# A change to a kernel

A Trainium2 kernel in raw Bass. Each change is traced through the code before it is run; then its result is given, and at the end why.

## The inputs

From the reference program:

~~~python
kernel_name = 'mk_gnn_ffn_d1_gnn_r8_321a0a'
~~~

The reference program's inputs, by name, type and shape:

~~~text
x: float32 [6250, 512]
src: int32 [106250]
dst: int32 [106250]
L0_gnn_W_self: float32 [512, 512]
L0_gnn_b_self: float32 [512]
L0_gnn_W_neigh: float32 [512, 512]
L0_gnn_gamma: float32 [512]
L0_gnn_beta: float32 [512]
L0_gnn_alpha: float32 []
L0_ffn_gate_weight: float32 [16, 512]
L0_ffn_w1: float32 [16, 256, 512]
L0_ffn_w2: float32 [16, 512, 256]
~~~

## The kernel

This version passes the check below. Parts that the changes do not touch are left out, as marked.

~~~python
import concourse.bass as bass
from concourse import mybir
from contextlib import ExitStack
P = 128
N, D, EXPERTS, FF = 6250, 512, 16, 256
EDGES = 106250
CHUNKS = D // P
TILES = -(-N // P)
TAIL = N - (TILES - 1) * P
HALF = 4
PARTS = -(-TILES // HALF)
UNROLL = 2 * HALF
# ... lines 13 to 15 left out
GROUPS = -(-EDGES // GE_EDGES)
GROUP_CHUNKS = -(-GROUPS // P)
STEPS = GROUPS + TILES
GRING = 4
# ... lines 20 to 25 left out
TILE_FIELD = 64
ZBITS = 18
LIST_AT = (2, 5, 10, 14)
HELD = 14
SUMS = 8
LIST_TILES = 16
SELF_AT = (17, 19, 21, 23, 25)
SLOTS = -(-2 * N // P) + EXPERTS
RING = 6
BY_PE = (0, 1, 2, 3, 4, 5)
# ... lines 36 to 39 left out
BLOCKS = -(-TILES // BLOCK)
# ... lines 41 to 60 left out
class Count:
    def __init__(self, eng, sem, start):
        self.eng, self.sem, self.start, self.n = eng, sem, start, 0
    def link(self, ins):
        ins.then_inc(self.sem, 1)
        self.n += 1
        self.eng.wait_ge(self.sem, self.start + self.n)
# ... lines 68 to 71 left out
def rows_of(i):
    return TAIL if i == TILES - 1 else P
def build(nc, x, src, dst, w_self, b_self, w_neigh, gamma, beta, alpha, gate_t, w1_t, w2_t, out):
    f32, f16, bf16, i32 = mybir.dt.float32, mybir.dt.float16, mybir.dt.bfloat16, mybir.dt.int32
# ... lines 76 to 78 left out
    ds = bass.ds
    ctx = ExitStack()
    with ctx:
        def sem(name):
            return ctx.enter_context(nc.semaphore(name))
        def sems(name, n):
            return [sem(f"{name}{i}") for i in range(n)]
        def sb(name, shape, dt=f32):
            return ctx.enter_context(nc.sbuf_tensor(name, shape, dt))
        table = nc.dram_tensor("table", [N, 2 * D], f16).ap()
        x1_d = nc.dram_tensor("x1_d", [TILES * P, D], f32).ap()
        x2_d = nc.dram_tensor("x2_d", [1 + N, 2 * D], f16).ap()
        w1s_d = nc.dram_tensor("w1s_d", [EXPERTS * P, 2 * CHUNKS * FF], f16).ap()
        max_d = nc.dram_tensor("max_d", [1, P], f32).ap()
        spare = nc.dram_tensor("spare", [16 * GRING, 2 * D], f16).ap()
        slots = sb("slots", [P, TILES, D])
        slots16 = slots[:, :, :].bitcast(f16)
        xt = slots16.rearrange("p t (a c n) -> p t a c n", a=2, c=CHUNKS)
        wparts = sb("wparts", [P, 2, 2, CHUNKS, D], f16)
        wsp, wnp = wparts[:, 0, :, :, :], wparts[:, 1, :, :, :]
        gwp = sb("gwp", [P, 2, CHUNKS, EXPERTS], f16)
        gammab = sb("gammab", [P, D])
        betab = sb("betab", [P, D])
        alphab = sb("alphab", [P, 1])
        alpha_less = sb("alpha_less", [P, 1])
        ident = sb("ident", [P, P])
        identh = sb("identh", [P, P], f16)
        identb = sb("identb", [P, P], bf16)
        ones = sb("ones", [P, P])
        before = sb("before", [P, EXPERTS + 1])
        before16 = sb("before16", [P, P], bf16)
        ones16 = sb("ones16", [P, P], bf16)
        onesh = sb("onesh", [P, 1], f16)
        shift = sb("shift", [EXPERTS, EXPERTS + 1])
        iota_row = sb("iota_row", [P, P])
        iota_p = sb("iota_p", [P, GROUP_CHUNKS])
        pick = sb("pick", [P, EXPERTS])
# ... lines 116 to 122 stand in the diff
        nmr = sb("nmr", [P, TILES])
        inv = sb("inv", [P, TILES])
        first = sb("first", [P, TILES, EXPERTS], bf16)
        second = sb("second", [P, TILES, EXPERTS], bf16)
        top = sb("top", [P, 2, TILES])
# ... lines 128 to 141 left out
        def cut(words, start=None):
            if start is not None:
                place[0] = start
            a = place[0]
            place[0] += words
            assert place[0] <= WORK, place[0]
            return work[:, a:a + words]
# ... lines 149 to 164 left out
        mixw = sb("mixw", [P, 2, TILES, EXPERTS])
# ... lines 166 to 196 left out
        flatw = mixw[:, :, :, :].rearrange("p k t e -> p (k t e)")
# ... lines 198 to 208 left out
        w1 = cut(CHUNKS * EXPERTS * FF, 0).bitcast(f16).rearrange("p (e c a n) -> p e c a n", e=EXPERTS, c=CHUNKS, a=2)
        hid = cut(RING * FF, CHUNKS * EXPERTS * FF).rearrange("p (b n) -> p b n", b=RING)
        old = wparts[:, :, :, :, :].rearrange("p w a c n -> p (w a c n)")
        lists_at = [0]
        def cut_o(words):
            lists_at[0] += words
            assert lists_at[0] <= RING * D
            return old[:, 2 * (lists_at[0] - words):2 * lists_at[0]].bitcast(f32)
# ... lines 217 to 219 left out
        posi, hii, loi = (per_pick(cut_o(2 * TILES).bitcast(i32)) for _ in range(3))
# ... lines 221 to 225 left out
        x2t = old[:, RING * 2 * D:RING * 2 * D + 4 * D].rearrange("p (b a c n) -> p b a c n", b=2, a=2, c=CHUNKS)
        xft = old[:, 0:RING * 2 * D].rearrange("p (b a c n) -> p b a c n", b=RING, a=2, c=CHUNKS)
        xf = slots16[:, TILES - HELD:TILES - SUMS, :]
        sums = slots[:, TILES - SUMS:TILES, :].rearrange("p t (h f) -> p (t h) f", f=FF)
        idx2 = betab[:, 2 * SLOTS:3 * SLOTS].bitcast(i32)
        expk = betab[0:1, SLOTS:2 * SLOTS].bitcast(i32)
        es = sb("es", [P, 8])
        block_at = sb("block_at", [P, BLOCKS])
        steps49 = sb("steps49", [EXPERTS, TILES])
# ... lines 235 to 252 stand in the diff
        draft = ps[:, DRAFT_AT, :]
        def bank16(b, dt=f16):
            return ps[:, b, :].bitcast(dt)
        s_const, s_edge, s_pad = sem("s_const"), sem("s_edge"), sem("s_pad")
        s_wn, s_w = sem("s_wn"), sem("s_w")
        a_mv = sem("a_mv")
        a_x, a_st = sems("a_x", UNROLL), sems("a_st", HALF)
        a_stat, a_xs, a_t, a_hi, a_lo, a_mm, a_zhi, a_z = [sem(f"a_{n}") for n in ("stat", "xs", "t", "hi", "lo", "mm", "zhi", "z")]
        b_cmp, b_cnt, b_later, b_jb, b_hit, b_fin, b_idx, b_rel, b_row, b_done = [
            sem(f"b_{n}") for n in ("cmp", "cnt", "later", "jb", "hit", "fin", "idx", "rel", "row", "done")]
        w_max, w_tr, w_diag, w_bc, w_scale, w_hi, w_lo = [sem(f"w_{n}") for n in
                                                          ("max", "tr", "diag", "bc", "scale", "hi", "lo")]
        v_max, v_all, v_hi, v_split, v_st, v_ld, v_w1 = [sem(f"v_{n}") for n in ("max", "all", "hi", "split", "st", "ld", "w1")]
        c_g = sems("c_g", GRING)
        c_step, c_away, c_hot, c_ev, c_mm, c_self = [sem(f"c_{n}") for n in ("step", "away", "hot", "ev", "mm", "self")]
        d_x, d_st = sems("d_res", 2), sems("d_st", 2)
        d_x1, d_x2, d_t2, d_xt = [sem(f"d_{n}") for n in ("x1", "x2", "t2", "xt")]
        d_lg, d_mask, d_pos, d_x2st, d_zero = [sem(f"d_{n}") for n in ("lg", "mask", "pos", "x2st", "zero")]
        i_row, i_lo, i_low, i_map, i_met, i_turn, i_idx = [sem(f"i_{n}") for n in ("row", "lo", "low", "map", "met", "turn", "idx")]
        i_free, i_gap = sem("i_free"), sem("i_gap")
        e_cnt, e_n, e_base, e_reach, e_list, e_done = [sem(f"e_{n}") for n in ("cnt", "n", "base", "reach", "list", "done")]
        f_x, f_g = sems("f_x", RING), sems("f_g", RING)
        f_zero, f_t, f_xt, f_mm, f_pre, f_hid, f_acc = [sem(f"f_{n}") for n in ("zero", "t", "xt", "mm", "pre", "hid", "acc")]
        g_w2 = sems("g_w2", 4)
        g_sum, g_diag, g_y, g_ys, g_rep, g_yst = [sem(f"g_{n}") for n in
                                                               ("sum", "diag", "y", "ys", "rep", "yst")]
# ... lines 279 to 284 stand in the diff
                body(it, UNROLL, P)
            body(ROUNDS, 1, TAIL)
        LAST = PARTS - 1
        def steps(eng, body):
            for it in range(PARTS):
                body(it, BODY, True)
            with eng.Fori(PARTS, LATE // BODY) as it:
# ... lines 292 to 295 left out
        def chunks16(a, rows):
            return a.rearrange("p (a c n) -> p a c n", a=2, c=CHUNKS)[:, :, :, 0:rows]
        block = ctx.enter_context(nc.Block())
        @block.sync
        def _(sp):
# ... lines 301 to 304 left out
            def load_x(i):
                r = rows_of(i)
# ... lines 307 to 336 left out
            def load_res(it, b, rows=P):
# ... lines 338 to 340 left out
                sp.dma_start(xl[0:rows, b % 2, :], x[ds((HALF * it + b) * P, rows), :]).then_inc(d_x[b % 2], 16)
            def load_w1(it, b):
                j = HALF * it + b
                sp.wait_ge(v_max, j + 1)
                sp.dma_start(stage[:, :, :].rearrange("p c n -> p (c n)"), w1_t[ds(j * P, P), :]).then_inc(v_ld, 16)
            def store_x1(it, b, rows=P):
                sp.wait_ge(d_x1, HALF * it + b + 1)
                sp.dma_start(x1_d[ds((HALF * it + b) * P, rows), :], xl[0:rows, b % 2, :]).then_inc(d_st[b % 2], 16)
            def load_split(it, b):
# ... lines 350 to 352 left out
                sp.dma_start(stage[:, :, :].rearrange("p c n -> p (c n)"), w1_t[ds((j - SPLIT_AT) * P, P), :]).then_inc(v_ld, 16)
            def store_split(it, b):
# ... lines 355 to 357 left out
                sp.dma_start(w1s_d[ds((j - SPLIT_AT) * P, P), :], halved[:, :, :, :].rearrange("p c a n -> p (c a n)")).then_inc(v_st, 16)
            def store_x2(it, b, rows=P):
# ... lines 360 to 364 left out
                sp.dma_start(x2_d[ds(j * P + 1, rows), :].unsqueeze(1), slots16[0:rows, ds(j, 1), :]).then_inc(d_x2st, 16)
# ... lines 366 to 385 left out
            with sp.Fori(0, EXPERTS // HALF) as it:
# ... lines 387 to 390 left out
            sp.dma_start(wall[:, :], max_d.to_broadcast([P, P])).then_inc(v_all, 16)
            gnn(EXPERTS // HALF)
            with sp.Fori(SPLIT_AT // HALF, (SPLIT_AT + EXPERTS) // HALF) as it:
                gnn(it, split=True)
            with sp.Fori((SPLIT_AT + EXPERTS) // HALF, LAST - 1) as it:
# ... lines 396 to 405 left out
            store_x1(LAST, 0, TAIL)
            store_x2(LAST, 0, TAIL)
            for b in range(2):
                sp.wait_ge(d_st[b], 16 * (1 + len(range(b, TILES, 2))))
            for e in (9, 10, 11, 14):
# ... lines 411 to 441 stand in the diff
                    sp.wait_ge(g_x, ready(i))
                    sp.dma_start(out[ds(i * P, rows), :], slots[0:rows, ds(i, 1), :]).then_inc(g_out, 16)
            rounds(sp, store_out)
            sp.wait_ge(g_out, 16 * TILES)
        @block.gpsimd
        def _(pool):
            ln = Count(pool, p_link, 0)
# ... lines 449 to 451 left out
            pool.memset(ones[:, :], 1.0)
            ln.link(pool.memset(ones16[:, :], 1.0))
            pool.memset(mv[:, :, :], 1.0)
            pool.iota(iota_row[:, :], pattern=[[1, P]], base=0, channel_multiplier=0, **loose)
            pool.iota(iota_p[:, :], pattern=[[P, GROUP_CHUNKS]], base=0, channel_multiplier=1, **loose)
            ln.link(pool.affine_select(out=ident[:, :], in_=ones[:, :], compare_op=ALU.is_equal, fill=0.0, base=0,
                                       pattern=[[-1, P]], channel_multiplier=1))
            pool.iota(bounds[:, :], pattern=[[P, TILES - 1]], base=P, channel_multiplier=0, **loose)
            pool.iota(kvals[:, :], pattern=[[1, STEPS]], base=0, channel_multiplier=0, **loose).then_inc(s_const, 1)
            pool.iota(token_less[:, :].rearrange("p t -> p t"), pattern=[[-P, TILES]], base=-1, channel_multiplier=-1, **loose)
            pool.memset(onesh[:, :], 1.0)
            pool.memset(zero[:, :], 0.0)
            pool.memset(top[:, :, :], 0.0)
            pool.memset(first[:, :, :], 0.0)
            pool.memset(second[:, :, :], 0.0)
            pool.iota(pick[:, :], pattern=[[-1, EXPERTS]], base=EXPERTS, channel_multiplier=0, **loose)
            pool.iota(token[:, :].rearrange("p (b t) -> p b t", b=BLOCKS), pattern=[[0, BLOCKS], [P, BLOCK]], base=1,
                      channel_multiplier=1, **loose)
# ... lines 470 to 474 left out
            pool.affine_select(out=before[:, :], in_=ones[:, 0:EXPERTS + 1], compare_op=ALU.is_gt, fill=0.0, base=0,
                               pattern=[[1, EXPERTS + 1]], channel_multiplier=-1)
            pool.affine_select(out=before16[:, :], in_=ones16[:, :], compare_op=ALU.is_gt, fill=0.0, base=0,
                               pattern=[[1, P]], channel_multiplier=-1)
            pool.affine_select(out=shift[:, :], in_=ones[0:EXPERTS, 0:EXPERTS + 1], compare_op=ALU.is_equal, fill=0.0,
                               base=-1, pattern=[[1, EXPERTS + 1]], channel_multiplier=-1).then_inc(s_const, 1)
# ... lines 481 to 501 left out
            for to, what in ((ws[:, :, :], w_self.rearrange("(c p) n -> p c n", p=P)),
                             (gw[:, :, :], gate_t.rearrange("(c p) n -> p c n", p=P)),
                             (bself[:, :], b_self.to_broadcast([P, D])), (alphab[:, :], alpha.to_broadcast([P, 1])),
                             (gammab[:, :], gamma.to_broadcast([P, D])), (betab[:, :], beta.to_broadcast([P, D]))):
                pool.dma_start(to, what).then_inc(s_w, 16)
            pool.wait_ge(s_const, 2)
            for n, s in enumerate(c_g):
# ... lines 509 to 518 left out
            for g in range(GROUPS):
                if g >= GRING:
                    at = pool.value_load(finrow[0:1, g - GRING:g - GRING + 1], min_val=HOTS + 1, max_val=HOTS + STEPS)
                    pool.wait_ge(c_step, at)
                    pool.nop(nofuse=True)
                for w in range(GT):
                    t = GT * g + w
                    pool.indirect_dma_start(
                        out=gath[:, g % GRING, w, :], out_offset=None, in_=table[:, :],
                        in_offset=bass.IndirectOffsetOnAxis(ap=idx_all[:, t:t + 1], axis=0)).then_inc(c_g[g % GRING], 16)
            pool.wait_ge(d_zero, 16)
# ... lines 530 to 535 stand in the diff
                    if b in BY_PE:
                        pool.wait_ge(f_t, len(BY_PE) * it + BY_PE.index(b) + 1)
                    else:
                        pool.wait_ge(f_x[b], 16 * it)
# ... lines 540 to 552 stand in the diff
            act.dma_start(wn[:, :, :], w_neigh.rearrange("(c p) n -> p c n", p=P)).then_inc(s_wn, 16)
            def normal(i):
                r, b = rows_of(i), i % UNROLL
                act.wait_ge(a_stat, i // HALF + 1)
                if i >= HALF:
# ... lines 558 to 560 left out
            def turned_high(i):
                r = rows_of(i)
# ... lines 563 to 565 left out
                act.copy(xt[:, i, 0, :, 0:r], ps[:, i % 2, :].rearrange("p (c n) -> p c n", c=CHUNKS)[:, :, 0:r]
                         ).then_inc(a_hi, 1)
            def neigh_high(i):
                r = rows_of(i)
# ... lines 570 to 572 left out
                act.activation(tb[0:r, i % HALF, 0:D], ps[0:r, 2 + i % 2, :], ACT.Copy, scale=2.0 ** -ZBITS).then_inc(a_zhi, 1)
# ... lines 574 to 604 left out
            def take_self(i):
                rows = rows_of(i)
                act.wait_ge(c_mm, i + 1)
                act.activation(slots[0:rows, i, :], ps[0:rows, 5 + i % 2, :], ACT.Copy,
                               scale=wscale[0:rows, 5:6]).then_inc(c_self, 1)
            def take_turned(i):
# ... lines 611 to 614 left out
                act.copy(x2t[:, i % 2, :, :, 0:r], chunks16(bank16(TURN_AT), r)).then_inc(d_xt, 1)
# ... lines 616 to 643 left out
            def lows(first, last):
                gaps(first)
                gaps(first + 1)
                for n in range(first, last):
# ... lines 648 to 658 left out
            lows(first_picks, len(picks))
            act.wait_ge(d_x2st, 16 * (1 + TILES))
            for i in range(TILES - SUMS, TILES):
                cleared = act.copy(slots[:, i, :], zero[:, :])
            cleared.then_inc(f_zero, 1)
# ... lines 664 to 671 stand in the diff
                act.activation(hid[:, b, :], hid[:, b, :], ACT.Silu, scale=wscale[:, 7:8]).then_inc(f_hid, 1)
            def evict(it, b):
                n = BY_PE.index(b)
                act.wait_ge(f_t, len(BY_PE) * (it + 1) + n + 1)
                act.wait_ge(f_mm, RING * it + b + 1)
                act.copy(xft[:, b, :, :, :], chunks16(bank16(6 + n % 2), P)).then_inc(f_xt, 1)
            act.activation(es[:, 6:7], wscale[:, 7:8], ACT.Silu)
            def slots_of(it, last=False):
                for b in range(RING):
                    for t in AHEAD_OF[b]:
                        if t < RING:
                            evict(it, t)
                        elif not last:
                            evict(it + 1, t - RING)
                    hidden(it, b)
            evict(0, 0)
            evict(0, 1)
# ... lines 689 to 702 stand in the diff
            pe.sem_inc(c_step, HOTS)
            pe.sem_inc(f_mm, RING)
            pe.sem_inc(f_t, len(BY_PE))
            def powers(n, cols, bank, turns):
                most(n, cols, bank, turns)
                spread(n, bank, turns)
            def most(n, cols, bank, turns):
                pe.wait_ge(w_max, turns)
                pe.transpose(ps[0:n, bank, 0:P], cols, ident[:, :]).then_inc(w_tr, 1)
            def spread(n, bank, turns):
                pe.wait_ge(w_diag, turns)
                pe.matmul(ps[:, bank, 256:256 + 2 * n], ones[0:n, :], wpow[0:n, 4:4 + 2 * n], start=True, stop=True).then_inc(w_bc, 1)
# ... lines 715 to 722 left out
            def count_passed():
                pe.wait_ge(b_cmp, 1)
                for c in range(GROUP_CHUNKS):
                    last = pe.matmul(ps[0:NJ, 6, 0:1], passed[:, c, :], ones[:, 0:1], start=c == 0,
# ... lines 727 to 732 left out
            def tiles_of_steps():
                pe.wait_ge(b_later, 1)
                pe.matmul(ps[:, 7, 0:STEPS], ones[0:NJ, :], later[0:NJ, :], start=True, stop=True).then_inc(b_jb, 1)
# ... lines 736 to 742 left out
            def ends():
# ... lines 744 to 746 left out
                pe.matmul(ps[0:1, 4, 256:256 + NJ], turnat[0:NJ, :], ident[0:NJ, 0:NJ], start=True, stop=True).then_inc(b_row, 1)
# ... lines 748 to 777 left out
            def side(i):
                rows = rows_of(i)
                pe.wait_ge(c_self, i + 1)
                to = ps[0:rows, 5 + i % 2, :]
                split_mm(to, lambda a, c: xt[:, i, a, c, 0:rows], lambda w, c: wsp[:, w, c, :], CHUNKS).then_inc(c_mm, 1)
# ... lines 783 to 791 left out
            def step(it, s):
                k = BODY * it + s
                both = pe.value_load(steprow[0:1, ds(k, 1)], min_val=TILE_FIELD * 2 * GRING + 1,
                                     max_val=TILE_FIELD * (GROUPS - 1 + 2 * GRING) + TILES)
# ... lines 796 to 826 left out
            def place(n):
                count = BATCH[n][1]
                wide = count * EXPERTS
                to = ps[:, POS_AT[n], 0:wide]
                pe.wait_ge(d_mask, n + 1)
                pe.matmul(to, before16[:, :], mask[:, 0:count, :].rearrange("p b e -> p (b e)"), start=True, stop=False)
                if n:
                    pe.matmul(to, ones16[:, :], totals[:, n - 1, :].unsqueeze(1).to_broadcast([P, count, EXPERTS]),
# ... lines 835 to 849 left out
                        place(0)
            steps(pe, body)
            gate(TILES - 2)
            turn_x2(TILES - 1)
            gate(TILES - 1)
# ... lines 855 to 861 stand in the diff
            pe.matmul(ps[:, 4, :], zero16[:, 0:P], zero16[:, 0:D], start=True, stop=True, skip_group_check=True)
            pe.wait_ge(i_low, 2 * len(LOW_ACT[0]))
            for turn_no, n in enumerate(MAP_ORDER):
                pe.wait_ge(i_lo, turn_no + 1)
                if any(j % TILES in LOW_ACT[1] for j in range(n * MAPPED, (n + 1) * MAPPED)):
                    pe.wait_ge(i_low, 2 * sum(len(tiles) for tiles in LOW_ACT))
                for j in range(n * MAPPED, (n + 1) * MAPPED):
                    block = j % TILES // BLOCK
                    last = pe.matmul(ps[:, 4, block * SLOTS:(block + 1) * SLOTS], hots_lo[:, j, :], hots_hi[:, j, 0:SLOTS],
# ... lines 871 to 873 left out
            pe.wait_ge(e_done, 1)
            def hidden(it, b):
                k = RING * it + b
                e = pe.value_load(expk[0:1, ds(k, 1)], min_val=0, max_val=EXPERTS - 1)
                if b in BY_PE:
                    pe.wait_ge(f_xt, len(BY_PE) * (it + 1) + BY_PE.index(b) + 1)
                else:
                    pe.wait_ge(f_x[b], 16 * (it + 1))
                pe.wait_ge(f_pre, k + 1)
                for c in range(CHUNKS):
                    both, high = w1[:, ds(e, 1), c, :, :], w1[:, ds(e, 1), c, 0, :]
                    pe.matmul(ps[:, HBANK + b, :].rearrange("p (u a n) -> p u a n", u=1, a=2), xft[:, b, 0, c, :], both,
                              start=c == 0, stop=c == CHUNKS - 1, skip_group_check=True)
                    last = pe.matmul(ps[:, HBANK + b, FF:2 * FF].unsqueeze(1), xft[:, b, 1, c, :], high,
                                     start=False, stop=c == CHUNKS - 1, skip_group_check=True)
                last.then_inc(f_mm, 1)
            def turn(it, b):
                n = BY_PE.index(b)
                pe.wait_ge(f_g[b], 16 * (it + 1))
                pe.wait_ge(f_xt, len(BY_PE) * (it + 1) + n - 1)
                for j in range(2 * CHUNKS):
                    last = pe.transpose(bank16(6 + n % 2)[:, j * P:(j + 1) * P], xf[:, b, j * P:(j + 1) * P], identh[:, :])
                last.then_inc(f_t, 1)
            def slots_of(it, last=False):
                for b in range(RING):
                    hidden(it, b)
                    for t in AHEAD_OF[b]:
                        if t < RING:
                            turn(it, t)
                        elif not last:
                            turn(it + 1, t - RING)
            turn(0, 0)
            turn(0, 1)
# ... lines 907 to 942 stand in the diff
            rounds(pe, mix)
        @block.vector
        def _(dve):
            dve.sem_inc(g_x, CREDIT)
# ... lines 947 to 950 left out
            dve.sem_inc(f_acc, RING)
            dve.sem_inc(f_pre, RING)
            dve.sem_inc(f_xt, len(BY_PE))
            ln = Count(dve, v_link, 0)
# ... lines 955 to 957 left out
            def rstd_chain(ln, scale):
                v, g, f = var[:, 0:1], guess[:, 0:1], fix[:, 0:1]
                ln.link(dve.tensor_scalar(g.bitcast(i32), v.bitcast(i32), -0.5, float(MAGIC), ALU.mult, ALU.add))
                for times_three in (3.0, 12.0):
                    ln.link(dve.tensor_scalar(f, g, g, v, ALU.mult, ALU.mult))
                    ln.link(dve.scalar_tensor_tensor(g, f, times_three, g, ALU.subtract, ALU.mult))
                ln.link(dve.tensor_scalar(f, g, g, v, ALU.mult, ALU.mult))
                ln.link(dve.tensor_scalar(f, f, -0.5 * scale / 16 ** 3, 1.5 * scale / 16, ALU.mult, ALU.add))
                ln.link(dve.tensor_tensor(g, f, g, ALU.mult))
            def powers(n, bank, to, turns):
# ... lines 968 to 976 left out
                dve.tensor_scalar(w[:, 4 + n:4 + 2 * n], ident[0:n, 0:n], w[:, 1:2], None, ALU.mult).then_inc(w_diag, 1)
# ... lines 978 to 980 left out
            def passed_tiles():
# ... lines 982 to 988 left out
                dve.tensor_tensor(passed[:, :, :], bounds[:, :].unsqueeze(1).to_broadcast([P, GROUP_CHUNKS, NJ]),
                                  most[:, :].unsqueeze(2).to_broadcast([P, GROUP_CHUNKS, NJ]), ALU.is_gt).then_inc(b_cmp, 1)
# ... lines 991 to 1013 left out
            def distances():
                dve.memset(negd[:, STEPS * GT:(STEPS + 3) * GT], 0.0)
                dve.wait_ge(b_rel, 2)
                dve.scalar_tensor_tensor(negd[:, 0:STEPS * GT].rearrange("p (k w) -> p w k", w=GT),
                                         jall[:, :].unsqueeze(1).to_broadcast([P, GT, STEPS]), float(P),
                                         ps[:, 4:4 + GT, 0:STEPS], ALU.mult, ALU.subtract).then_inc(b_fin, 1)
            def end_rows():
                dve.wait_ge(b_row, 1)
                dve.tensor_scalar(finrow[0:1, :], ps[0:1, 4, 0:GROUP_CHUNKS * P], float(HOTS), None, ALU.add)
                dve.tensor_scalar(turnrow[0:1, 0:NJ], ps[0:1, 4, 256:256 + NJ], float(HOTS + 1), None, ALU.add).then_inc(b_done, 1)
# ... lines 1024 to 1038 left out
            def turned_low(i):
                r = rows_of(i)
                dve.wait_ge(a_hi, i + 1)
                dve.tensor_tensor(xt[:, i, 1, :, 0:r], ps[:, i % 2, :].rearrange("p (c n) -> p c n", c=CHUNKS)[:, :, 0:r],
                                  xt[:, i, 0, :, 0:r], ALU.subtract).then_inc(a_lo, 1)
            def neigh_low(i):
                r = rows_of(i)
                dve.wait_ge(a_zhi, i + 1)
                dve.scalar_tensor_tensor(tb[0:r, i % HALF, D:2 * D], ps[0:r, 2 + i % 2, :], 2.0 ** -ZBITS, tb[0:r, i % HALF, 0:D],
                                         ALU.mult, ALU.subtract).then_inc(a_z, 1)
# ... lines 1049 to 1057 left out
            def self_low():
                dve.wait_ge(w_hi, CHUNKS + 1)
                dve.scalar_tensor_tensor(wsp[:, 1, :, :], ws[:, :, :], wscale[:, 1:2], wsp[:, 0, :, :], ALU.mult, ALU.subtract)
                dve.scalar_tensor_tensor(gwp[:, 1, :, :], gw[:, :, :], wscale[:, 2:3], gwp[:, 0, :, :],
                                         ALU.mult, ALU.subtract).then_inc(w_lo, 1)
# ... lines 1063 to 1075 left out
            for c in range(CHUNKS):
                dve.wait_ge(w_hi, c + 1)
                dve.scalar_tensor_tensor(wnp[:, 1, c, :], wn[:, c, :], wscale[:, 0:1], wnp[:, 0, c, :],
                                         ALU.mult, ALU.subtract).then_inc(w_lo, 1)
# ... lines 1080 to 1102 left out
            def gnn(it, b, rows=P, maxima=False, split=False, tail=False, closing=False):
# ... lines 1104 to 1138 left out
                dve.scalar_tensor_tensor(x1, x1, up1, u, ALU.mult, ALU.add).then_inc(d_x1, 1)
# ... lines 1140 to 1144 left out
                dve.tensor_tensor(lo, u1, hi, ALU.subtract).then_inc(d_x2, 1)
# ... lines 1146 to 1201 left out
            def route(n):
                t0, tiles = BATCH[n]
                rows = P
# ... lines 1205 to 1208 left out
                wide = lambda a: a.unsqueeze(2).to_broadcast([rows, tiles, EXPERTS])
# ... lines 1210 to 1242 left out
                dve.nop(nofuse=True).then_inc(d_mask, 1)
            def rows_to(n):
# ... lines 1245 to 1247 left out
                for k, pickd in enumerate((first, second)):
                    ln.link(dve.tensor_tensor(prod[:, m, :], ps[:, POS_AT[n], 0:tiles * EXPERTS].rearrange("p (b e) -> p b e", b=tiles),
                                              pickd[:, at, :], ALU.mult))
                    ln.link(dve.tensor_reduce(posf[:, k, at], prod[:, m, :], X, ALU.add))
# ... lines 1252 to 1258 left out
            def lows(tiles):
                for t in tiles:
                    for k in range(2):
                        dve.tensor_scalar(hots_lo[:, k * TILES + t, :], iota16[:, :], lof[:, k, t:t + 1], token[:, t:t + 1],
                                          ALU.is_equal, ALU.mult)
            ln = Count(dve, v_link, count)
# ... lines 1265 to 1270 left out
            lows(range(LOW_ACT[0].stop, BATCH[0][1]))
            route(1)
            rows_to(1)
            E1 = EXPERTS + 1
            dve.wait_ge(e_cnt, 1)
# ... lines 1276 to 1282 stand in the diff
            ln.link(dve.tensor_copy(kslot, ps[:, 3, 0:EXPERTS]))
            dve.tensor_copy(es[0:E1, 2:3], ps[0:E1, 3, 64:65])
            ln.link(dve.tensor_scalar(hif[:, :, TILES - 1], hif[:, :, TILES - 1], nowhere[:, 0:1], None, ALU.add))
            for k, pickd in enumerate((first, second)):
                ln.link(dve.tensor_tensor(picked, pickd[:, :, :], kslot.unsqueeze(1).to_broadcast([P, TILES, EXPERTS]), ALU.mult))
                ln.link(dve.tensor_reduce(kb[:, k, :], picked, X, ALU.add))
            ln.link(dve.tensor_tensor(hi16, hif, kb, ALU.add))
            dve.tensor_scalar(reach[:, :], iota_row[0:E1, 0:SLOTS], es[0:E1, 2:3], None, ALU.is_ge).then_inc(e_reach, 1)
            flat_hi = hi16.rearrange("p k t -> p (k t)")
            for n in MAP_ORDER:
                some = slice(n * MAPPED, (n + 1) * MAPPED)
                dve.tensor_tensor(hots_hi[:, some, 0:SLOTS], iota16[:, 0:SLOTS].unsqueeze(1).to_broadcast([P, MAPPED, SLOTS]),
                                  flat_hi[:, some].unsqueeze(2).to_broadcast([P, MAPPED, SLOTS]), ALU.is_equal).then_inc(i_lo, 1)
            dve.wait_ge(i_map, 1)
            found = ps[:, 4, 0:BLOCKS * SLOTS].rearrange("p (b s) -> p b s", b=BLOCKS)
            rows = prod.rearrange("p t e -> p (t e)")[:, 0:BLOCKS * SLOTS].rearrange("p (b s) -> p b s", b=BLOCKS)
            ln.link(dve.scalar_tensor_tensor(rows, found, 0.0, block_at[:, :].unsqueeze(2).to_broadcast([P, BLOCKS, SLOTS]),
                                             ALU.is_gt, ALU.mult))
            ln.link(dve.tensor_tensor(rows, rows, found, ALU.add))
# ... lines 1302 to 1310 stand in the diff
            dve.tensor_tensor(top[:, 1, :], top[:, 1, :], top[:, 0, :], ALU.mult).then_inc(g_soft, 1)
            count += ln.n
            def gather(it, b):
                k = RING * it + b
                e = dve.value_load(expk[0:1, ds(k, 1)], min_val=0, max_val=EXPERTS - 1)
                dve.wait_ge(f_acc, RING + k)
                dve.wait_ge(f_hid, k + 1)
                dve.tensor_tensor(sums[:, ds(e, 1), :], sums[:, ds(e, 1), :], hid[:, b:b + 1, :], ALU.add).then_inc(f_acc, 1)
            dve.wait_ge(e_done, 1)
            dve.wait_ge(f_zero, 1)
            def halves(it, b):
                k = RING * it + b
                dve.wait_ge(f_mm, RING + k + 1)
                dve.wait_ge(f_acc, k + 1)
                dve.tensor_reduce(hid[:, b, :], ps[:, HBANK + b, :].rearrange("p (a n) -> p n a", a=2), X, ALU.add).then_inc(f_pre, 1)
            with dve.Fori(0, SLOTS // RING) as it:
                for b in range(RING):
                    halves(it, b)
                    if b:
# ... lines 1330 to 1371 stand in the diff
                for b in range(n):
                    i = UNROLL * it + b
                    slot = slots[0:rows, ds(i, 1), :]
                    dve.wait_ge(g_o, ready(i))
                    dve.tensor_tensor(slot, slot, ps[0:rows, MIX_BANKS[b % 4], :].unsqueeze(1), ALU.add).then_inc(g_x, 1)
            rounds(dve, mix)
def kernel(x, src, dst, L0_gnn_W_self, L0_gnn_b_self, L0_gnn_W_neigh, L0_gnn_gamma, L0_gnn_beta, L0_gnn_alpha,
# ... lines 1379 to 1382 left out
    arrays = {
        "x": x, "src": src, "dst": dst,
        "w_self": L0_gnn_W_self, "b_self": np.asarray(L0_gnn_b_self).reshape(1, D), "w_neigh": L0_gnn_W_neigh,
        "gamma": np.asarray(L0_gnn_gamma).reshape(1, D), "beta": np.asarray(L0_gnn_beta).reshape(1, D),
        "alpha": np.asarray(L0_gnn_alpha).reshape(1, 1),
        "gate_t": np.asarray(L0_ffn_gate_weight).T,
        "w1_t": np.asarray(L0_ffn_w1).reshape(EXPERTS, FF, CHUNKS, P).transpose(0, 3, 2, 1).reshape(EXPERTS * P, CHUNKS * FF),
        "w2_t": np.asarray(L0_ffn_w2).transpose(0, 2, 1),
# ... lines 1391 to 1394 left out
    args.append(nc.dram_tensor("out_x", (N, D), mybir.dt.float32, kind="ExternalOutput").ap())
# ... lines 1396 to 1398 left out
~~~

## The check

Each version is built for the chip and then run in the instruction-level simulator with its race detector on. The run must end, and the outputs must be finite and agree with the reference within bounds. A version can fail by a data race, a semaphore race, a deadlock, NaN or inf, wrong values, a read of memory that it has not written, or a refusal by the build. The simulator fills memory that was never written with NaN and refuses most reads of bytes that still belong to an earlier tile.

## Change 1, to the kernel above

~~~diff
--- before.py
+++ after.py
@@ -116,7 +116,12 @@
         token = sb("token", [P, BLOCKS * BLOCK])
         iota16 = sb("iota16", [P, P], f16)
         token_less = sb("token_less", [P, TILES])
-        kbase = sb("kbase", [EXPERTS, EXPERTS])
+        kbase = sb("kbase", [EXPERTS, EXPERTS + 1])
+        kend = sb("kend", [1, EXPERTS], i32)
+        cdiag = sb("cdiag", [EXPERTS, EXPERTS])
+        shares = sb("shares", [P, EXPERTS])
+        means = sb("means", [P, 2, EXPERTS])
+        less = sb("less", [P, 3])
         valid = sb("valid", [P, 1])
         nowhere = sb("nowhere", [P, 1])
         rstd1 = sb("rstd1", [P, TILES])
@@ -235,18 +240,23 @@
         reach = sb("reach", [EXPERTS + 1, SLOTS])
         erow = gammab[:, 0:4 * SLOTS].rearrange("p (a k) -> p a k", a=4)
         w2 = cut(EXPERTS * 2 * D, 0).rearrange("p (e c n) -> p e c n", e=EXPERTS, c=2)
-        yp = cut(D).bitcast(bf16).rearrange("p (a n) -> p a n", a=2)
+        yhigh = cut(D // 2).bitcast(bf16)
         ystack, ylow = cut(D // 2).bitcast(bf16), cut(D)
         STACKED = TILES * 8 * EXPERTS
         MIX_BANKS = (3, 4, 6, 7)
+        GROUP4 = EXPERTS // 4
         stack = old[:, 0:STACKED].bitcast(bf16).rearrange("p (t n) -> p t n", t=TILES)
         FOURS = -(-TILES // 4)
-        after = old[:, STACKED:STACKED + 4 * 448].bitcast(f32)
-        diag = after[:, 0:512].rearrange("p (c e f) -> p c e f", c=2, e=EXPERTS)
-        same = after[:, 512:768].rearrange("p (e f) -> p e f", e=EXPERTS)
-        rep = after[0:EXPERTS, 768:896]
+        RAW = 28
+        raw = slots[:, RAW:TILES - HELD, :].rearrange("p t n -> p (t n)")[:, 0:STACKED // 2].bitcast(bf16).rearrange(
+            "p (t n) -> p t n", t=TILES)
+        after = old[:, STACKED:STACKED + 2 * 640].bitcast(f32)
+        same = after[:, 0:EXPERTS * 32].rearrange("p (e m) -> p e m", e=EXPERTS)
+        rep = after[:, EXPERTS * 32:EXPERTS * 32 + P]
+        diag = flatw[:, 0:2 * EXPERTS * 32].rearrange("p (c e m) -> p c e m", c=2, e=EXPERTS)
+        TURNED = (1, 2, 3, 4)
         zero = sb("zero", [P, D])
-        y16 = mixw[0:EXPERTS, 1, :, :].rearrange("p t e -> p (t e)")[:, 0:D]
+        y16 = flatw[:, 2 * EXPERTS * 32:2 * EXPERTS * 32 + D]
         ps = ctx.enter_context(nc.psum_tensor("ps", [P, 8, 512], f32))
         HBANK = 0
         TURN_AT, DRAFT_AT = 5, 4
@@ -279,6 +289,7 @@
         g_ex, g_exd, g_soft, g_mixw, g_rt, g_rts, g_o, g_x, g_out = [sem(f"g_{n}") for n in
                                                                      ("ex", "exd", "soft", "mixw", "rt", "rts", "o", "x", "out")]
         f_back = sem("f_back")
+        g_share, g_stack = sem("g_share"), sem("g_stack")
         v_link, r_link, k_link, p_link, q_link = sem("v_link"), sem("r_link"), sem("k_link"), sem("p_link"), sem("q_link")
         def rounds(eng, body):
             with eng.Fori(0, ROUNDS) as it:
@@ -411,31 +422,32 @@
                 load_w1s(e)
             def load_x1(i, rows):
                 sp.dma_start(slots[0:rows, ds(i, 1), :], x1_d[ds(i * P, rows), :].unsqueeze(1)).then_inc(f_back, 16)
-            def turn_slots(it, loads):
-                sp.wait_ge(f_mm, RING * it + RING)
-                sp.nop(nofuse=True)
-                for b in range(RING):
-                    k = RING * it + b
-                    if b not in BY_PE:
-                        sp.wait_ge(f_g[b], 16 * (it + 1))
-                        sp.nop(nofuse=True)
-                        sp.wait_ge(f_mm, k + 1)
-                        sp.nop(nofuse=True)
-                        sp.dma_start_transpose(xft[:, b, :, :, :].rearrange("p a c n -> p (a c) n"), xf[:, b, :]).then_inc(f_x[b], 16)
-                    if loads and b % 3 == 2:
-                        load_x1(2 * it + b // 3, P)
+            def load_w2(e):
+                if e < EXPERTS - 1:
+                    through = sp.value_load(kend[0:1, e:e + 1], min_val=RING, max_val=RING + SLOTS)
+                    sp.wait_ge(f_mm, through)
+                    sp.nop(nofuse=True)
+                else:
+                    sp.wait_ge(f_mm, SLOTS + RING)
+                sp.dma_start(w2[:, e, :, :], w2_t[e, :, :].rearrange("(c p) n -> p c n", p=P)).then_inc(g_w2[e // 4], 16)
             sp.wait_ge(d_lg, TILES)
             sp.wait_ge(i_map, 1)
-            early_loads = (TILES - HELD) // 2
-            with sp.Fori(0, early_loads) as it:
-                turn_slots(it, True)
-            for i in range(2 * early_loads, TILES - HELD):
-                load_x1(i, P)
-            sp.wait_ge(f_mm, SLOTS + RING)
+            for it in range(EXPERTS + 1):
+                sp.wait_ge(f_mm, RING * it + RING)
+                for i in (2 * it, 2 * it + 1) if 2 * it < RAW else ():
+                    load_x1(i, P)
+                if it == 1:
+                    sp.wait_ge(e_done, 1)
+                if it:
+                    load_w2(it - 1)
             for i in range(TILES - HELD, TILES - SUMS):
                 load_x1(i, P)
-            for e in range(EXPERTS):
-                sp.dma_start(w2[:, e, :, :], w2_t[e, :, :].rearrange("(c p) n -> p c n", p=P)).then_inc(g_w2[e // 4], 16)
+            sp.wait_ge(g_sum, 1)
+            for i in range(TILES - SUMS, TILES):
+                load_x1(i, rows_of(i))
+            sp.wait_ge(g_rt, FOURS)
+            for i in range(RAW, TILES - HELD):
+                load_x1(i, P)
             def store_out(it, n, rows):
                 for b in range(n):
                     i = UNROLL * it + b
@@ -530,6 +542,47 @@
             pool.wait_ge(d_t2, TILES)
             pool.wait_ge(d_x2st, 16 * (1 + TILES))
             pool.wait_ge(i_idx, 1)
+            lq = Count(pool, q_link, 0)
+            part = lambda k: raw[:, :, k * EXPERTS:(k + 1) * EXPERTS]
+            w = mixw[:, 0, :, :]
+            wide = lambda k: top[:, k, :].unsqueeze(2).to_broadcast([P, TILES, EXPERTS])
+            def beside(k):
+                if k == 10:
+                    lq.link(pool.memset(rep[:, :], 0.0))
+                if k in (14, 18, 22, 26):
+                    j = (k - 14) // 4
+                    lq.link(pool.affine_select(out=rep.rearrange("p (a e) -> p a e", a=8), in_=rep.rearrange("p (a e) -> p a e", a=8),
+                                               compare_op=ALU.not_equal, fill=1.0, base=j - 4 * 32 * j,
+                                               pattern=[[0, 8], [-1, EXPERTS]], channel_multiplier=4))
+                if k == 30:
+                    lq.link(pool.memset(same[:, :, :], 1.0))
+                if k == 34:
+                    apart = same.rearrange("p (q j) m -> p q j m", j=4)
+                    lq.link(pool.affine_select(out=apart, in_=apart, compare_op=ALU.is_equal, fill=0.0, base=0,
+                                               pattern=[[1, GROUP4], [0, 4], [-1, 32]], channel_multiplier=0))
+                if k == 38:
+                    pool.wait_ge(g_soft, 1)
+                    lq.link(pool.tensor_tensor(mixw[:, 0, :, :], first[:, :, :], wide(0), ALU.mult))
+                if k == 42:
+                    lq.link(pool.tensor_tensor(mixw[:, 1, :, :], second[:, :, :], wide(1), ALU.mult))
+                if k == 46:
+                    lq.link(pool.tensor_tensor(w, w, mixw[:, 1, :, :], ALU.add))
+                if k == 50:
+                    lq.link(pool.tensor_copy(part(0), w))
+                if k in (54, 58):
+                    pool.tensor_copy(part(2 + (k - 54) // 2), part(0))
+                if k == 62:
+                    lq.link(pool.tensor_tensor(w, w, part(0), ALU.subtract))
+                if k == 66:
+                    lq.link(pool.tensor_copy(part(1), w))
+                if k in (70, 74):
+                    pool.tensor_copy(part(3 + (k - 70) // 2), part(1))
+                if k == 78:
+                    lq.link(pool.tensor_tensor(w, w, part(1), ALU.subtract))
+                if k == 82:
+                    lq.link(pool.tensor_copy(part(6), w))
+                if k == 86:
+                    pool.tensor_copy(part(7), part(6)).then_inc(g_stack, 1)
             for k in range(SLOTS):
                 it, b = divmod(k, RING)
                 if it:
@@ -540,13 +593,7 @@
                 pool.indirect_dma_start(
                     out=xf[:, b, :], out_offset=None, in_=x2_d[:, :],
                     in_offset=bass.IndirectOffsetOnAxis(ap=idx2[:, k:k + 1], axis=0)).then_inc(f_g[b], 16)
-            pool.wait_ge(g_soft, 1)
-            wide = lambda k: top[:, k, :].unsqueeze(2).to_broadcast([P, TILES, EXPERTS])
-            for k, pickd in enumerate((first, second)):
-                last = pool.tensor_tensor(mixw[:, k, :, :], pickd[:, :, :], wide(k), ALU.mult)
-            lq = Count(pool, q_link, 0)
-            lq.link(last)
-            pool.tensor_tensor(mixw[:, 0, :, :], mixw[:, 0, :, :], mixw[:, 1, :, :], ALU.add).then_inc(g_mixw, 1)
+                beside(k)
         @block.scalar
         def _(act):
             act.sem_inc(c_self, 2)
@@ -664,8 +711,6 @@
             act.wait_ge(w_scale, 3)
             act.wait_ge(g_ex, 1)
             act.activation(top[:, 1, :], top[:, 1, :], ACT.Exp, scale=wscale[:, 6:7]).then_inc(g_exd, 1)
-            def load_x1(i, rows):
-                act.dma_start(slots[0:rows, ds(i, 1), :], x1_d[ds(i * P, rows), :].unsqueeze(1)).then_inc(f_back, 16)
             def hidden(it, b):
                 k = RING * it + b
                 act.wait_ge(f_pre, RING + k + 1)
@@ -689,14 +734,14 @@
             with act.Fori(0, SLOTS // RING - 1) as it:
                 slots_of(it)
             slots_of(SLOTS // RING - 1, last=True)
-            act.wait_ge(g_sum, 1)
-            for i in range(TILES - SUMS, TILES):
-                load_x1(i, rows_of(i))
-            for q in range(FOURS):
+            def turned_weights(q):
                 n, last_rows = min(4, TILES - 4 * q), rows_of(min(4 * q + 3, TILES - 1))
                 wide = (n - 1) * P + last_rows
                 act.wait_ge(g_rt, q + 1)
-                act.copy(stack[:, 4 * q:4 * q + n, :].rearrange("p t n -> p (t n)")[:, 0:wide], ps[:, 1 + q % 2, 0:wide]).then_inc(g_rts, 1)
+                act.copy(stack[:, 4 * q:4 * q + n, :].rearrange("p t n -> p (t n)")[:, 0:wide],
+                         ps[:, TURNED[q % 4], 0:wide]).then_inc(g_rts, 1)
+            for q in range(FOURS):
+                turned_weights(q)
         @block.tensor
         def _(pe):
             pe.sem_inc(g_o, CREDIT)
@@ -855,7 +900,7 @@
             place(1)
             pe.matmul(ps[0:EXPERTS, 2, 0:1], totals[:, len(BATCH) - 1, :], ones16[:, 0:1], start=True, stop=True).then_inc(e_cnt, 1)
             pe.wait_ge(e_n, 1)
-            pe.matmul(ps[:, 3, 0:EXPERTS], ones[0:EXPERTS, :], kbase[:, :], start=True, stop=True)
+            pe.matmul(ps[:, 3, 0:EXPERTS + 1], ones[0:EXPERTS, :], kbase[:, :], start=True, stop=True)
             pe.matmul(ps[0:EXPERTS + 1, 3, 64:65], before[0:EXPERTS, :], es[0:EXPERTS, 1:2], start=True, stop=True).then_inc(e_base, 1)
             pe.wait_ge(e_reach, 1)
             pe.matmul(ps[:, 3, 128:128 + SLOTS], ones[0:EXPERTS + 1, :], reach[:, :], start=True, stop=True).then_inc(e_list, 1)
@@ -907,36 +952,46 @@
             with pe.Fori(0, SLOTS // RING - 1) as it:
                 slots_of(it)
             slots_of(SLOTS // RING - 1, last=True)
+            def turn_weights(q):
+                if q >= 4:
+                    pe.wait_ge(g_rts, q - 3)
+                for i in range(4 * q, min(4 * q + 4, TILES)):
+                    rows = rows_of(i)
+                    last = pe.matmul(ps[:, TURNED[q % 4], i % 4 * P:i % 4 * P + rows], raw[0:rows, i, :], identb[0:rows, 0:rows],
+                                     start=True, stop=True)
+                last.then_inc(g_rt, 1)
+            pe.wait_ge(g_stack, 1)
+            pe.wait_ge(f_pre, RING + SLOTS - 1)
+            for q in range(4):
+                turn_weights(q)
+            pe.matmul(ps[:, 7, 64:64 + EXPERTS], ones[0:EXPERTS, :], cdiag[:, :], start=True, stop=True).then_inc(g_share, 1)
             pe.wait_ge(f_acc, RING + SLOTS)
             for c in range(FF // P):
                 for e in range(EXPERTS):
                     last = pe.matmul(ps[:, 7, c * EXPERTS + e:c * EXPERTS + e + 1], sums[:, e, c * P:(c + 1) * P], ones[:, 0:1],
                                      start=True, stop=True)
             last.then_inc(g_sum, 1)
+            for q in range(4, 6):
+                turn_weights(q)
             pe.wait_ge(g_diag, 1)
-            for e in range(EXPERTS):
-                if e % 4 == 0:
-                    pe.wait_ge(g_w2[e // 4], 16 * 4)
+            for q in range(GROUP4):
+                pe.wait_ge(g_w2[q], 16 * 4)
                 for c in range(FF // P):
-                    last = pe.matmul(ps[0:EXPERTS, 0, :], diag[:, c, e, :], w2[:, e, c, :],
-                                     start=e == 0 and c == 0, stop=e == EXPERTS - 1 and c == FF // P - 1)
+                    for j in range(4):
+                        last = pe.matmul(ps[32 * j:32 * j + 32, 0, :], diag[:, c, 4 * q + j, :], w2[:, 4 * q + j, c, :],
+                                         start=q == 0 and c == 0, stop=q == GROUP4 - 1 and c == FF // P - 1)
+                if q < GROUP4 - 1:
+                    turn_weights(6 + 2 * q)
+                    turn_weights(7 + 2 * q)
             last.then_inc(g_y, 1)
+            turn_weights(FOURS - 1)
             pe.wait_ge(g_ys, 1)
-            pe.matmul(ps[:, 5, :], rep[0:EXPERTS, :], y16[0:EXPERTS, :], start=True, stop=True).then_inc(g_rep, 1)
-            for q in range(FOURS):
-                if q >= 2:
-                    pe.wait_ge(g_rts, q - 1)
-                for i in range(4 * q, min(4 * q + 4, TILES)):
-                    rows = rows_of(i)
-                    last = pe.matmul(ps[:, 1 + q % 2, i % 4 * P:i % 4 * P + rows], stack[0:rows, i, :], identb[0:rows, 0:rows],
-                                     start=True, stop=True)
-                last.then_inc(g_rt, 1)
+            pe.matmul(ps[:, 5, :], rep[:, :], y16[:, :], start=True, stop=True).then_inc(g_rep, 1)
+            pe.wait_ge(g_rts, FOURS)
             pe.wait_ge(g_yst, 1)
             def mix(it, n, rows):
                 for b in range(n):
                     i = UNROLL * it + b
-                    if b % 4 == 0:
-                        pe.wait_ge(g_rts, 2 * it + b // 4 + 1)
                     pe.wait_ge(g_x, reuse(i, 4))
                     pe.matmul(ps[0:rows, MIX_BANKS[b % 4], :], stack[:, ds(i, 1), 0:rows], ystack[:, :],
                               start=True, stop=True).then_inc(g_o, 1)
@@ -1276,7 +1331,7 @@
             ln.link(dve.tensor_copy(es[0:EXPERTS, 0:1], ps[0:EXPERTS, 2, 0:1]))
             ln.link(dve.tensor_scalar(steps49[:, :], steps49[:, :], es[0:EXPERTS, 0:1], None, ALU.is_lt))
             ln.link(dve.tensor_reduce(es[0:EXPERTS, 1:2], steps49[:, :], X, ALU.add))
-            dve.tensor_scalar(kbase[:, :], before[0:EXPERTS, 0:EXPERTS], es[0:EXPERTS, 1:2], None, ALU.mult).then_inc(e_n, 1)
+            dve.tensor_scalar(kbase[:, :], before[0:EXPERTS, :], es[0:EXPERTS, 1:2], None, ALU.mult).then_inc(e_n, 1)
             dve.tensor_tensor(top[:, 1, :], top[:, 1, :], top[:, 0, :], ALU.subtract).then_inc(g_ex, 1)
             lows(range(BATCH[1][0], LOW_ACT[1].start))
             dve.wait_ge(e_base, 1)
@@ -1302,9 +1357,11 @@
             ln.link(dve.tensor_reduce(idxf[:, 0:SLOTS], rows.rearrange("p b s -> p s b"), X, ALU.add))
             dve.tensor_copy(idx2, idxf[:, 0:SLOTS]).then_inc(i_idx, 1)
             dve.wait_ge(e_list, 1)
+            dve.tensor_scalar(kend[0:1, :], ps[0:1, 3, 1:EXPERTS + 1], float(RING), None, ALU.add)
             dve.tensor_scalar(expk[0:1, :], ps[0:1, 3, 128:128 + SLOTS], float(EXPERTS), -1.0, ALU.min, ALU.add).then_inc(e_done, 1)
             ln.link(dve.tensor_scalar(es[0:EXPERTS, 4:5], es[0:EXPERTS, 0:1], 1.0, None, ALU.max))
-            dve.reciprocal(es[0:EXPERTS, 5:6], es[0:EXPERTS, 4:5])
+            ln.link(dve.reciprocal(es[0:EXPERTS, 5:6], es[0:EXPERTS, 4:5]))
+            dve.tensor_scalar(cdiag[:, :], ident[0:EXPERTS, 0:EXPERTS], es[0:EXPERTS, 5:6], None, ALU.mult).then_inc(e_done, 1)
             dve.wait_ge(g_exd, 1)
             ln.link(dve.tensor_scalar(top[:, 0, :], top[:, 1, :], 1.0, None, ALU.add))
             ln.link(dve.reciprocal(top[:, 0, :], top[:, 0, :]))
@@ -1330,42 +1387,27 @@
                         gather(it, b - 1)
                 gather(it, RING - 1)
             ln = Count(dve, v_link, count)
-            dve.wait_ge(g_mixw, 1)
-            dve.wait_ge(f_mm, RING + SLOTS)
-            part = lambda k: stack[:, :, k * EXPERTS:(k + 1) * EXPERTS]
-            w = mixw[:, 0, :, :]
-            for k, copies in ((0, (2, 4)), (1, (3, 5)), (6, (7,))):
-                ln.link(dve.tensor_copy(part(k), w))
-                for c in copies:
-                    last = dve.tensor_copy(part(c), part(k))
-                if k != 6:
-                    ln.link(dve.tensor_tensor(w, w, part(k), ALU.subtract))
-            dve.tensor_copy(rep[0:EXPERTS, :].rearrange("p (a e) -> p a e", a=8),
-                            ident[0:EXPERTS, 0:EXPERTS].unsqueeze(1).to_broadcast([EXPERTS, 8, EXPERTS]))
-            ln.link(dve.tensor_tensor(same, pick[:, :].unsqueeze(2).to_broadcast([P, EXPERTS, EXPERTS]),
-                                      pick[:, :].unsqueeze(1).to_broadcast([P, EXPERTS, EXPERTS]), ALU.is_equal))
+            for n, start in enumerate((32, 96, 112)):
+                last = dve.tensor_scalar(less[:, n:n + 1], iota_p[:, 0:1], float(start), 1.0 if n == 1 else -1.0, ALU.is_ge, ALU.mult)
+            ln.link(last)
+            ln.link(dve.tensor_tensor(less[:, 0:1], less[:, 0:1], less[:, 1:2], ALU.add))
+            dve.tensor_tensor(less[:, 0:1], less[:, 0:1], less[:, 2:3], ALU.add)
+            dve.wait_ge(g_share, 1)
+            ln.link(dve.tensor_copy(shares[:, :], ps[:, 7, 64:64 + EXPERTS]))
             dve.wait_ge(g_sum, 1)
+            ln.link(dve.tensor_tensor(means[:, :, :], ps[:, 7, 0:2 * EXPERTS].rearrange("p (c e) -> p c e", c=2),
+                                      shares[:, :].unsqueeze(1).to_broadcast([P, 2, EXPERTS]), ALU.mult))
             for c in range(FF // P):
-                last = dve.tensor_tensor(diag[:, c, :, :], same,
-                                         ps[:, 7, c * EXPERTS:(c + 1) * EXPERTS].unsqueeze(2).to_broadcast([P, EXPERTS, EXPERTS]),
-                                         ALU.mult)
+                last = dve.tensor_tensor(diag[:, c, :, :], same, means[:, c, :].unsqueeze(2).to_broadcast([P, EXPERTS, 32]), ALU.mult)
             last.then_inc(g_diag, 1)
             dve.wait_ge(g_y, 1)
-            dve.tensor_scalar(y16[0:EXPERTS, :], ps[0:EXPERTS, 0, :], es[0:EXPERTS, 5:6], None, ALU.mult).then_inc(g_ys, 1)
+            dve.tensor_copy(y16[:, :], ps[:, 0, :]).then_inc(g_ys, 1)
             dve.wait_ge(g_rep, 1)
-            yr = ps[:, 5, :]
-            ln.link(dve.tensor_copy(yp[:, 0, :], yr))
-            ln.link(dve.tensor_tensor(ylow, yr, yp[:, 0, :], ALU.subtract))
-            ln.link(dve.tensor_copy(yp[:, 1, :], ylow))
-            dve.tensor_scalar(es[:, 6:7], iota_p[:, 0:1], float(7 * EXPERTS), None, ALU.is_ge)
-            ln.link(dve.tensor_tensor(ylow, ylow, yp[:, 1, :], ALU.subtract))
-            dve.tensor_copy(ystack[0:32, :], yp[0:32, 0, :])
-            dve.tensor_copy(ystack[32:64, :], yp[32:64, 1, :])
-            dve.tensor_copy(ystack[64:96, :], ylow[64:96, :])
-            ln.link(dve.tensor_scalar(ylow[96:128, :], yp[96:128, 1, :], es[96:128, 6:7], None, ALU.mult))
-            ln.link(dve.tensor_scalar(es[:, 7:8], es[:, 6:7], -1.0, 1.0, ALU.mult, ALU.add))
-            dve.scalar_tensor_tensor(ystack[96:128, :], yp[96:128, 0, :], es[96:128, 7:8], ylow[96:128, :], ALU.mult,
-                                     ALU.add).then_inc(g_yst, 1)
+            yr, third = ps[:, 5, :], slice(64, 96)
+            ln.link(dve.tensor_copy(yhigh, yr))
+            ln.link(dve.scalar_tensor_tensor(ystack[:, :], yhigh, less[:, 0:1], yr, ALU.mult, ALU.add))
+            ln.link(dve.tensor_tensor(ylow[third, :], yr[third, :], yhigh[third, :], ALU.subtract))
+            dve.tensor_tensor(ystack[third, :], ylow[third, :], ystack[third, :], ALU.subtract).then_inc(g_yst, 1)
             count += ln.n
             dve.wait_ge(f_back, 16 * TILES)
             def mix(it, n, rows):
~~~

### Trace

1. Hunks in order.
 - Buffers: `kbase` gets 17 columns; `kend`, `cdiag`, `shares`, `means`, `less` are new.
 - Aliases: `yp` gives way to `yhigh`; `raw` lies over slots 28 to 34; `same` and `rep` lie in `old`; `diag` and `y16` lie in `flatw`.
 - Semaphores `g_share` and `g_stack` are added.
 - sync: transposes go; x1 loads are re-cut; `load_w2` waits per expert.
 - gpsimd: `beside(k)` builds the stack parts, `rep` and `same`.
 - scalar: the x1 loads leave; turned copies use banks 1 to 4.
 - tensor: `turn_weights` is interleaved; a share matmul goes to bank 7; y is column-tiled in bank 0.
 - vector: `kend`, `cdiag`, `less`, `shares`, `means` and a shorter `ystack` chain.

2. Sizes. TILES = 49, SLOTS = 98 + 16 = 114, 19 rounds of 6, FOURS = 13, STACKED = 6272. `raw` needs 3136 fp32 words, and slots 28..34 give 7 × 512 = 3584. `after` ends at 6272 + 1280 = 7552 of 8192 f16 columns; `same` takes 512 words and `rep` 128, which is 640. `flatw` has 2 × 49 × 16 = 1568 words; `diag` takes 0..1023 and `y16` 1024..1535. New SBUF is about 340 bytes per partition; the total cannot be formed from the printed lines.

3. Could `load_w2(e)` overwrite weights in use? `w1` for one expert is 4·2·256 f16 = 1024 words, and `w2` for one expert is 2·512 = 1024 words, both from word 0, so the ranges match. `before` column e+1 is 1 for partitions 0..e, so the `kbase` matmul's columns 1..16 give slots through expert e. `kend` adds RING, and PE begins with `pe.sem_inc(f_mm, RING)`, so `sp.wait_ge(f_mm, through)` means that every matmul of expert e has finished. Padding slots have `expk` = min(count,16) − 1 = 15, and expert 15 waits for 120. `kend` is written before the instruction carrying the first `e_done`, and SP waits for `e_done` at it = 1. This closes.

4. Does `e_done` with two increments confuse its waits? Every printed wait asks for 1, and both increments come from the vector queue in order, with the `expk` write first. PE needs `cdiag` only after `f_pre` ≥ 119, which the vector engine raises after that write. No semaphore fault.

5. x1 loads. it = 0 loads 0,1; it = 6 loads 12,13; it = 13 loads 26,27. Then come 35..40 after `f_mm` ≥ 120, which follows the last use of `xf`; 41..48 after `g_sum`; 28..34 after `g_rt` ≥ 13, when `raw` has been read. The sum is 28 + 6 + 8 + 7 = 49, matching `f_back` at 16 × TILES. BY_PE holds all six slots, so the deleted transposes never ran.

6. `beside`. Are the parts the old ones? k = 54, 58 copy part 0 to parts 2 and 4; k = 70, 74 copy part 1 to 3 and 5; part 6 goes to 7. That is the old layout. `g_soft` at k = 38 is raised before the vector engine's slot loop and depends on nothing the pool has left to do. Dependent steps are linked, and `g_stack` follows them. `rep` and `same` overwrite the `x2t` range, but the pool has waited for `i_idx`, which follows `i_map` and so the tensor engine's gate work. Operands are all SBUF, legal for GpSimd.

7. `rep` and `same`. `same` is 1 where q = m, so expert 4q+j lands on partition 32j+q. `rep` fills where j − 128j + 4p − e = 0; at p = 32j+q that is e = 4q+j. The unused rows of each quadrant receive zeros from `diag`, so `y16` is written on all 128 partitions. Each j clears its own quadrant of bank 0 at q = 0, c = 0. The mapping is right.

8. `turn_weights`. Calls run 0..3, 4..5, then 6,7, 8,9, 10,11, then 12: thirteen. Bank reuse waits for `g_rts` ≥ q − 3, that is, the copy four groups back. `f_pre` ≥ 6 + 113 means `halves` up to k = 112 are done, so banks 1 to 4 are free; only bank 5 may still be in use. Scalar overwrites `xft` with `stack` only after `g_rt`, behind all hidden matmuls. MIX banks 3 and 4 wait for `g_rts` = 13. No cycle appears.

9. `ystack`. `less` is 0 below 32, −1 for 32..95, 0 for 96..111 and −1 from 112. This gives high, middle, high, middle; the third quadrant becomes (yr − high) − middle. It equals the old pieces, and the VectorE inputs start in one quadrant each with at most one from PSUM.

10. Bank 7. PE issues `pe.matmul(ps[:, 7, 64:64 + EXPERTS], ... cdiag ...).then_inc(g_share, 1)`, then `pe.wait_ge(f_acc, RING + SLOTS)`, then 32 matmuls into `ps[:, 7, 0:32]`. The vector engine raises the last `f_acc` in `gather` of k = 113, then runs the `less` operations, then `dve.wait_ge(g_share, 1)`, then `dve.tensor_copy(shares[:, :], ps[:, 7, 64:64 + EXPERTS])`. Does anything hold the 32 matmuls until that copy is done?

11. The only wait before them is `f_acc` ≥ 120, met before the copy is even issued. `g_share` orders the copy after the share matmul, not before the sums. The next link back to PE, `g_diag`, comes after the sums. So the VectorE read and the TensorE writes of bank 7, all partitions, are unordered. If `f_acc` arrives last, PE starts its sums while the vector engine does five small `less` operations, and the copy falls inside the run. If `g_share` arrives last, both start together.

12. Do the disjoint columns save it? Columns 64..79 and 0..31 share no bytes, and a start flag clears bits rather than data, so the share values would survive by themselves. The Trainium skill's PSUM page states, however, that a TensorE write and a VectorE read in one bank and quadrant collide even at disjoint columns, with wrong data read; access must be guarded by bank. The finding stands: an unordered bank conflict.

13. Compare the neighbouring handshakes: `spread` waits for `w_diag` after the vector engine has read the transposed columns, and the `e_list` matmul into bank 3 waits for `e_reach`, after the reads of columns 0..15 and 64. Those guard by bank; the new share read has no such return signal.

14. Weighing. Aliases, counts, weight reuse and the split arithmetic close. The one open place is bank 7 between the share copy and the sum matmuls, on practically every schedule. The forecast is a data race in the form of a PSUM bank conflict; the remaining doubt is whether the detector goes by bank or by bytes.

Verdict before the run: it fails with a data race (chance of passing: 40 in 100).

### Result

The version failed with a data race.

~~~text
PsumBankConflict: PSUM bank conflict (core 0): DVE READ(ps) and the earlier PE WRITE(ps) both use PSUM bank 7, partitions 0-31, and nothing orders them: the earlier instruction is PE instruction #7426 and engine DVE is only synchronized with PE instructions through #7415.
Prior Instruction I-24433 :  PE Matmult out=[dt.float32@ps_set+3594:[[4096, 128], [1, 1]]] in=[dt.float32@ones_set:[[128, 128], [1, 1]], dt.float32@slots_set+23552:[[25088, 128], [1, 128]]] start_tensor_calc=True stop_tensor_calc=True tile_size=(128, 128) tile_position=(0, 0) 
Current Instruction I-28828 : DVE TensorCopy wait:S[g_share]>=1 out=[dt.float32@shares_set:[[16, 128], [1, 16]]] in=[dt.float32@ps_set+3648:[[4096, 128], [1, 16]]]  update:S[v_link]++1
~~~

## Trying a fix

Steps 10 to 12 found this fault: the message's DVE TensorCopy, waiting on `g_share`, reads bank 7 while PE #7426 writes a `sums` column; DVE is synchronized only through #7415. A repair can separate the banks or return a signal; bank 6 is free and needs no semaphore.

~~~diff
--- before.py
+++ after.py
@@ -965,5 +965,5 @@
             for q in range(4):
                 turn_weights(q)
-            pe.matmul(ps[:, 7, 64:64 + EXPERTS], ones[0:EXPERTS, :], cdiag[:, :], start=True, stop=True).then_inc(g_share, 1)
+            pe.matmul(ps[:, 6, 64:64 + EXPERTS], ones[0:EXPERTS, :], cdiag[:, :], start=True, stop=True).then_inc(g_share, 1)
             pe.wait_ge(f_acc, RING + SLOTS)
             for c in range(FF // P):
@@ -1394,5 +1394,5 @@
             dve.tensor_tensor(less[:, 0:1], less[:, 0:1], less[:, 2:3], ALU.add)
             dve.wait_ge(g_share, 1)
-            ln.link(dve.tensor_copy(shares[:, :], ps[:, 7, 64:64 + EXPERTS]))
+            ln.link(dve.tensor_copy(shares[:, :], ps[:, 6, 64:64 + EXPERTS]))
             dve.wait_ge(g_sum, 1)
             ln.link(dve.tensor_tensor(means[:, :, :], ps[:, 7, 0:2 * EXPERTS].rearrange("p (c e) -> p c e", c=2),
~~~

The last `evict` from bank 6 is slot 4 of round 18; PE's `hidden` waits for `f_xt` 119, which covers it. The next writer of bank 6 is `mix`, behind `g_yst`, which follows the share copy on the vector queue. `turn_weights` uses banks 1 to 4 and the sums keep bank 7. No count or space changes. The remaining risk is a second fault in the large change, hidden by this stop. Chance of passing: 82 in 100.

The patched version passed the check.

The run confirms that the share copy no longer conflicts with the sum matmuls and that no second fault appears in this check; the patched version was not run on a chip. The patch cures the fault by separating the banks. It adds no wait and gives up no part of the change. The two hunks form a pair and were tested only together.

## Why change 1 failed

Two engines may not use one PSUM bank and quadrant unordered, even when their bytes are disjoint. The rule comes from a skill page, and the check enforces it.

Before the change there was no share matmul. VectorE scaled y by the reciprocal counts itself, and its first printed read of bank 7 after the slot loop came behind `g_sum`, so the sums were complete by then.

A chip would be harmed where the two overlap: the Trainium skill's PSUM page reports `PSUM_COLLISION` and wrong read data even at disjoint columns. That is not run here.

The trace in hindsight. Steps 10 to 12 hold and decided the case. The result settles the closing doubt "whether the detector goes by bank or by bytes": it reports the bank, though the columns are disjoint. Step 13's remark on `spread` and `w_diag` rests on left-out lines of `powers`; the finding does not need it. No second fault was named, and the patched version, which differs only in the bank that holds the shares, passed.

To carry over. When two engines use the same quadrant of one PSUM bank, check that a semaphore orders the two accesses, whichever comes first; disjoint columns do not suffice, while another bank or another quadrant does.
